# A change to a kernel

A Trainium2 kernel in raw Bass. Each change is traced through the code before it is run; then its result is given, and at the end why.

## The inputs

The reference program's inputs, by name, type and shape:

~~~text
x: float32 [2, 1024, 256]
ctx_1024: float32 [2, 77, 256]
fside_1x16xSxS2_0: float32 [1, 16, 1024, 77]
mask_Bx1x1xS2_ff0: float32 [2, 1, 1, 77]
L0_attn_Wq: float32 [256, 256]
L0_attn_Wk: float32 [256, 256]
L0_attn_Wv: float32 [256, 256]
L0_attn_Wff: float32 [256, 256]
L0_attn_bff: float32 [256]
L0_xattn_Wq: float32 [256, 1024]
L0_xattn_Wk: float32 [256, 1024]
L0_xattn_Wv: float32 [256, 1024]
L0_xattn_Wo: float32 [1024, 256]
L0_xattn_bo: float32 [256]
L0_ffn_ln_g: float32 [256]
L0_ffn_ln_b: float32 [256]
L0_ffn_attn_w: float32 [256, 256]
L0_ffn_attn_b: float32 [256]
L0_ffn_gate_w: float32 [256, 8]
L0_ffn_w1: float32 [8, 256, 1024]
L0_ffn_b1: float32 [8, 1024]
L0_ffn_w2: float32 [8, 1024, 256]
L0_ffn_b2: float32 [8, 256]
L0_ffn_next_w: float32 [256, 256]
L0_ffn_next_b: float32 [256]
L1_attn_adj_rows: int32 [32768]
L1_attn_adj_cols: int32 [32768]
L1_attn_adj_vals: float32 [32768]
L1_attn_wq: float32 [256, 64]
L1_attn_wk: float32 [256, 64]
L1_attn_wv_w: float32 [256, 256]
L1_attn_wv_b: float32 [256]
L1_attn_qkv_w: float32 [256, 1536]
L1_attn_out_w: float32 [512, 256]
L1_attn_out_b: float32 [256]
L1_attn_conv_w: float32 [8, 1, 33, 1]
L1_xattn_Wq: float32 [256, 1024]
L1_xattn_Wk: float32 [256, 1024]
L1_xattn_Wv: float32 [256, 1024]
L1_xattn_Wo: float32 [1024, 256]
L1_ffn_Wg: float32 [8, 256, 256]
L1_ffn_Wu: float32 [8, 256, 256]
L1_ffn_Wd: float32 [8, 256, 256]
L1_ffn_Wr: float32 [256, 8]
L1_ffn_temperature: float32 [1]
~~~

## The kernel

This version passes the check below. Parts that the changes do not touch are left out, as marked.

~~~python
import math
from contextlib import ExitStack
import numpy as np
import concourse.bass as bass
from concourse import mybir
F32 = mybir.dt.float32
F32R = mybir.dt.float32r
BF16 = mybir.dt.bfloat16
I32 = mybir.dt.int32
ALU = mybir.AluOpType
ACT = mybir.ActivationFunctionType
AX = mybir.AxisListType.X
class Signal:
    def __init__(self, sem, raised=0):
        self.sem, self.raised, self.base, self.step = sem, raised, raised, 1
    def up(self):
        self.raised += self.step
        return self.sem, self.step
    def take(self, step):
        self.base, self.step = self.raised, step
# ... lines 21 to 27 left out
    def wait_ge(self, signal, n):
        self.wait_value(signal, signal.base + n * signal.step)
# ... lines 30 to 33 left out
    def step(self, ins, signal=None):
        signal = signal or self.order
        ins.then_inc(*signal.up())
        self.wait_ge(signal, signal.count)
# ... lines 38 to 45 left out
        orders = [self.lasting() for _ in range(5)]
        self.pe, self.dve, self.act, self.pool, self.sp = [
            Engine(e, o) for e, o in zip((nc.tensor, nc.vector, nc.scalar, nc.gpsimd, nc.sync), orders)]
        self.orders = orders
        self.ends, self.stages, self.begin = [], 0, self.lasting()
    def lasting(self, step=1):
        return self.idle.pop(0).take(step)
    def semaphore_for(self, step=1):
# ... lines 54 to 56 left out
    def signals(self, n, step=1):
        return [self.semaphore_for(step) for _ in range(n)]
# ... lines 59 to 81 left out
    def sb(self, c, name, shape, dt=F32):
        self.places[name] = self.nc.sbuf_base
        return c.enter_context(self.nc.sbuf_tensor(name, shape, dt))
    def over(self, name, first, skip, shape, dt=F32R):
        return self.nc.alloc_sbuf_tensor_at(name, shape, dt, offset=self.places[first] + skip)
def mm(pe, o, l, r, first=True, last=True):
    return pe.e.matmul(o, l, r, start=first, stop=last, skip_group_check=True)
def tt(v, o, a, b, op):
    return v.e.tensor_tensor(o, a, b, op)
def ts(v, o, a, s1, s2, op0, op1):
    if op1 is None:
        return v.e.tensor_scalar(o, a, s1, None, op0)
    return v.e.tensor_scalar(o, a, s1, s2, op0, op1)
def sst(v, o, a, s, b, op0, op1):
    return v.e.scalar_tensor_tensor(out=o, in0=a, scalar=s, in1=b, op0=op0, op1=op1)
# ... lines 97 to 104 left out
    for job in jobs:
# ... lines 106 to 112 left out
        self.K = K
        nc, sb = K.nc, K.sb
# ... lines 115 to 169 left out
        ins = ts(v, self.PL[:, 2:3], self.PL[:, 0:1], 64.0, None, ALU.is_lt, None)
# ... lines 171 to 175 left out
        ins = ts(v, self.PL[:, 2:3], self.PL[:, 2:3], 2.0 ** 100, None, ALU.mult, None)
# ... lines 177 to 194 left out
        ins = ts(v, self.GP[:, 1:2], self.PL[:, 0:1], -log4, 95 * log4, ALU.mult, ALU.add)
# ... lines 196 to 258 left out
    def send(self, g, n=1, lots=4):
        for _ in range(n):
            k = self.sent
            if k < 256 and k // 64 < lots:
                self.sent += 1
                g.wait_ge(self.ready_dve, k // 64 + 1)
                g.wait_ge(self.zero_out, 17)
                if k:
                    g.wait_ge(self.added[(k - 1) % 2], (k - 1) // 2 + 1)
                g.e.indirect_dma_start(self.adj, bass.IndirectOffsetOnAxis(ap=self.IXE[:, k:k + 1], axis=0),
                                       self.EE[:, k:k + 1], None,
                                       compute_op=ALU.add).then_inc(*self.added[k % 2].up())
# ... lines 271 to 273 left out
def halves(ap):
    return ap.rearrange("p (c n) -> p c n", c=2)
# ... lines 276 to 287 left out
    SA = K.SA
    for i in range(16):
        before(i)
        ins = v.e.bn_stats(SA[:, i, 0:6], K.X[:, i, :])
    v.step(ins)
    for i in range(16):
        ins = v.e.bn_aggr(SA[:, i, 6:8], SA[:, i, 0:6])
# ... lines 295 to 302 left out
def stage_a(K, block):
    A, X, XT, ident, bank = K.A, K.X, K.XT, K.ident, K.bank
    pe, v, s, g, sp = K.pe, K.dve, K.act, K.pool, K.sp
    c = ExitStack()
    sb = K.sb
# ... lines 308 to 313 left out
    QS = [sb(c, f"a_QS{i}", [128, 2, 1024], F32R) for i in range(3)]
    KS = [sb(c, f"a_KS{i}", [128, 2, 1024], F32R) for i in range(3)]
    HL = K.HL
# ... lines 317 to 319 left out
    WL = [PB[NP - 2 + i][:, 0, :].rearrange("p (k n) -> p k n", k=2) for i in range(2)]
    WP = [sb(c, f"a_{n}", [128, 2, 256]) for n in ("WQ", "WK")]
    WV = sb(c, "a_WV", [128, 2, 256])
# ... lines 323 to 339 left out
    xt_pe, xt_act, prep_pe, prep_act, prep_dve, prepv_pe, prepv_act = K.signals(7)
    smax_pe, smax_dve, mrow_dve, mrow_pe, mt_act, st_pe, st_act, pv_pe = K.signals(8)
    cx_in, ct_pe, ct_act = K.landing(), K.semaphore_for(), K.semaphore_for()
    ou_act, sel_pe, rb_dve, rq_dve, out_pe, out_dve, var_dve, sd_act, norm_done, xn_pe, xn_act = K.signals(11)
# ... lines 344 to 387 left out
        step = 4
# ... lines 389 to 442 left out
    jobs = list(schedule())
    nth = numbered(jobs)
    place, couples, singles = {("edges",): 7}, 0, 0
    for job in jobs:
        if job[0] in ("s", "out") or job[:3] == ("prep", 0, 0) or job == ("scale", 15):
# ... lines 448 to 451 left out
        elif job[0] in ("st", "xt", "prep", "prep_v", "turn", "ctx", "m") or job[0] == "sums":
# ... lines 453 to 455 left out
    for job in jobs:
# ... lines 457 to 468 left out
        for job in jobs:
# ... lines 470 to 582 left out
    def vector(_):
# ... lines 584 to 593 left out
        for job in jobs:
# ... lines 595 to 630 left out
            elif kind == "scale" and a[0] == 15:
# ... lines 632 to 634 left out
                for h in range(2):
                    cols = slice(256 * h, 256 * h + 256)
# ... lines 637 to 658 left out
    def stack(q, k, part):
# ... lines 660 to 664 left out
        S, parts = ((QS, (0, 1, 0)), (KS, (2, 2, 3)))[part % 2]
# ... lines 666 to 668 left out
    def scalar(_):
        s.wait_ge(eps_pool, 1)
        for job in jobs:
# ... lines 672 to 681 left out
            elif kind == "prep":
                b, gi, half, which = a
                cols = slice(half * 512, half * 512 + 512)
# ... lines 685 to 732 left out
            elif kind == "root":
                r, = a
                s.wait_ge(var_dve, r + 1)
                s.e.activation(K.SA[:, ROOTS[r], 9], K.SA[:, ROOTS[r], 7], ACT.Sqrt,
                               bias=K.epsc[:, 0:1]).then_inc(*sd_act.up())
    def gpsimd(_):
        g.step(g.e.memset(ident[:, :], 0.0))
        g.step(g.e.affine_select(out=ident[:, :], in_=ident[:, :], compare_op=ALU.not_equal, fill=1.0, base=0,
                                 pattern=[[-1, 128]], channel_multiplier=1), ident_pool)
# ... lines 742 to 748 left out
        g.step(g.e.affine_select(out=sel[:, :].rearrange("p (a b) -> p a b", a=4),
                                 in_=sel[:, :].rearrange("p (a b) -> p a b", a=4),
                                 compare_op=ALU.not_equal, fill=1.0, base=-16, pattern=[[-32, 4], [0, 32]],
                                 channel_multiplier=1), sel_pool)
        for job in jobs:
# ... lines 754 to 791 left out
        for job in jobs:
# ... lines 793 to 848 left out
class Weights:
    def __init__(self, K, WQ, WK, WV=None, WO=None):
        self.WQ, self.WK, self.WV, self.WO = WQ, WK, WV, WO
        self.wq_in, self.wk_in, self.wv_in, self.wo_in = [K.lasting(16) for _ in range(4)]
    def load(self, sp, A, which, name):
        if which in "qk":
            W, landed = (self.WQ, self.wq_in) if which == "q" else (self.WK, self.wk_in)
            for k in range(2):
                dma(sp, W[k], A[name][128 * k:128 * k + 128, :]).then_inc(*landed.up())
        else:
            W, landed = (self.WV, self.wv_in) if which == "v" else (self.WO, self.wo_in)
            dma(sp, W, A[name].rearrange("(c p) n -> p c n", p=128)).then_inc(*landed.up())
def stage_ctx(K, block, pre, scale, W, gate=None):
    A, X, XT, CT, bank = K.A, K.X, K.XT, K.CT, K.bank
    pe, v, s, g, sp = K.pe, K.dve, K.act, K.pool, K.sp
# ... lines 864 to 866 left out
    def sb(c, name, shape, area=None):
        if first:
            return K.sb(c, name, shape)
        area = area or ROOM
        size = 4 * math.prod(shape[1:])
        area[1] += -(-size // 32) * 32
        return K.over(name, area[0], area[1] - -(-size // 32) * 32, shape, F32)
# ... lines 874 to 903 left out
    wo_pe, y_dve, yb_dve, bm_pool, xt_pe, xt_act, xl_dve, var_dve, sd_act = K.signals(9)
# ... lines 905 to 983 left out
    jobs = list(schedule())
    nth = numbered(jobs)
    place, n = {}, 0
    for job in jobs:
        if job[0] in ("k", "wt", "vt"):
# ... lines 989 to 1004 left out
        for job in jobs:
# ... lines 1006 to 1119 left out
    def vector(_):
        K.behind(v)
        for job in jobs:
# ... lines 1123 to 1201 left out
            elif kind == "xt" and first:
                i, = a
                cols = slice(128 * i, 128 * i + 128)
# ... lines 1205 to 1218 left out
        for job in jobs:
# ... lines 1220 to 1290 left out
        for job in jobs:
# ... lines 1292 to 1305 left out
    def sync(_):
        def bias(*tiles):
# ... lines 1308 to 1319 left out
        for job in jobs:
# ... lines 1321 to 1343 left out
def stage_c(K, block):
    A, X, XT, ident, bank = K.A, K.X, K.XT, K.ident, K.bank
    pe, v, s, g, sp = K.pe, K.dve, K.act, K.pool, K.sp
    E = K.edges
    c = ExitStack()
    sb = K.sb
# ... lines 1350 to 1370 left out
    XH = [K.coarse[:, k, :] for k in range(2)]
# ... lines 1372 to 1384 left out
    wo_pe, wo_dve, var_dve, sd_act, norm_done, stat_dve, xt_pe, xt_act = K.signals(8)
    W = 32
# ... lines 1387 to 1514 left out
    jobs = list(schedule())
# ... lines 1516 to 1523 left out
    def tensor(_):
# ... lines 1525 to 1529 left out
        def product(w, P, bk, src):
            b = P // 8
            pe.wait_ge(ws_dve, 2 * P + 2 - w)
            if b:
                pe.wait_ge(fine_in, 2 if P > 8 else 1)
            fine = WVF if P > 8 else WOF
            high, low = WS[w]
            parts = [(W, part, k) for k in range(2) for W, part in (
# ... lines 1538 to 1541 left out
        for job in jobs:
            kind, *a = job
            if kind == "prep_k":
                P, half = a
# ... lines 1546 to 1549 left out
                product(1, P, bk, src).then_inc(*k_pe.up())
# ... lines 1551 to 1560 left out
            elif kind == "s":
                w, j = a
                P = w // 2
                kh, qt = divmod(j, 4)
                pe.wait_ge(qh_act, w + 1)
                pe.wait_ge(kh_act, 2 * P + kh + 1)
# ... lines 1567 to 1579 left out
            elif kind == "st":
                w, kt = a
                P, t = w // 2, 8 * w + kt
                bk = 2 + 2 * (t % 2)
                cols = slice(kt * 128, kt * 128 + 128)
                pe.wait_ge(ql_dve, w + 1)
                pe.wait_ge(kl_dve, 2 * P + kt // 4 + 1)
# ... lines 1587 to 1661 left out
    def vector(_):
        K.behind(v)
        for job in jobs:
            kind, *a = job
            if kind == "fine":
                P, w = a
                v.wait_ge(ws_act, 2 * P + 2 - w)
# ... lines 1669 to 1671 left out
            elif kind == "prep_k":
                P, half = a
                cols = slice(half * 512, half * 512 + 512)
                v.wait_ge(kh_act, nth[job])
                tt(v, KL[P % 2][:, cols], bank(prep_bank(P, True)), KH[P % 2][:, cols].bitcast(F32), ALU.subtract).then_inc(*kl_dve.up())
            elif kind == "prep_q":
                w, = a
                v.wait_ge(qh_act, w + 1)
                tt(v, QL[w % 3][:, :], bank(prep_bank(w // 2, False)), QH[w % 3][:, :].bitcast(F32), ALU.subtract).then_inc(*ql_dve.up())
# ... lines 1681 to 1725 left out
            elif kind == "out":
# ... lines 1727 to 1733 left out
                if t >= 7:
                    ins.then_inc(*var_dve.up())
            elif kind == "root":
                r, = a
                v.wait_ge(sd_act, r + 1)
                v.step(v.e.reciprocal(K.SA[:, ROOTS[r], 8], K.SA[:, ROOTS[r], 9]))
            elif kind == "norm":
# ... lines 1741 to 1743 left out
                v.step(v.e.bn_stats(K.SA[:, t, 0:6], X[:, t, :]))
                v.e.bn_aggr(K.SA[:, t, 6:8], K.SA[:, t, 0:6]).then_inc(*stat_dve.up())
    def scalar(_):
        K.behind(s)
        for job in jobs:
            kind, *a = job
            if kind == "coarse":
                P, w = a
                if P and w:
                    s.wait_ge(k_pe, 2 * P)
                elif P:
                    s.wait_ge(q_pe, 2 * P)
                if P % 8 == 1:
                    s.wait_ge(v_pe, 16 * (P // 8 + 1))
                for k in range(2):
                    ins = s.e.copy(WS[w][0][:, k, :], weight(w, P, k))
                ins.then_inc(*ws_act.up())
            elif kind == "prep_k":
                P, half = a
                cols = slice(half * 512, half * 512 + 512)
                s.wait_ge(k_pe, nth[job])
                if P > 1:
                    s.wait_ge(st_pe, 16 * (P - 1))
                s.e.copy(KH[P % 2][:, cols], bank(prep_bank(P, True))).then_inc(*kh_act.up())
            elif kind == "prep_q":
# ... lines 1769 to 1772 left out
                s.e.copy(QH[w % 3][:, :], bank(prep_bank(w // 2, False))).then_inc(*qh_act.up())
# ... lines 1774 to 1782 left out
            elif kind == "turn_ou":
                w, = a
                b, u = divmod(w, 16)
                p, qh = divmod(u, 2)
# ... lines 1787 to 1791 left out
                s.e.copy(OT[:, p, qh * 512:qh * 512 + 512], bank(6)).then_inc(*ou_act.up())
            elif kind == "sum" and not direct(a[0]):
# ... lines 1794 to 1797 left out
                s.e.copy(SR[:, :], bank(7)).then_inc(*sr_act.up())
            elif kind == "turn_x":
# ... lines 1800 to 1805 left out
                s.e.copy(halves(K.LS[:, kt % 4, :]), halves(bank(x_bank(b, kt))[:, 0:256])).then_inc(*xv_act.up())
            elif kind == "prep_v":
# ... lines 1808 to 1811 left out
                s.e.copy(VV[:, kt, 0:512], bank(2 + 2 * (kt % 2))).then_inc(*v_act.up())
            elif kind == "root":
                r, = a
                s.wait_ge(var_dve, r + 1)
                s.e.activation(K.SA[:, ROOTS[r], 9], K.SA[:, ROOTS[r], 7], ACT.Sqrt,
                               bias=K.epsc[:, 0:1]).then_inc(*sd_act.up())
            elif kind == "turn":
                t, = a
                s.wait_ge(xt_pe, t + 1)
                s.e.copy(XT[:, :, t * 128:t * 128 + 128], halves(bank(turn_bank(t))[:, 0:256])).then_inc(*xt_act.up())
    def gpsimd(_):
# ... lines 1823 to 1826 left out
        for job in jobs:
            kind, *a = job
            if kind == "send":
                E.send(g, a[0])
# ... lines 1831 to 1836 left out
            elif kind == "scale":
                w, = a
                b, u = divmod(w, 16)
                p, qh = divmod(u, 2)
# ... lines 1841 to 1847 left out
    def sync(_):
        K.behind(sp)
        for job in jobs:
# ... lines 1851 to 1887 left out
            elif kind == "recip":
# ... lines 1889 to 1894 left out
                for h in range(2):
                    dma(sp, RB[w % 2][64 * h:64 * h + 64, :],
                        rdram[64 * h:64 * h + 64, :].rearrange("p k -> (p k)").rearrange("(o n) -> o n", o=1).broadcast_to(
# ... lines 1898 to 1900 left out
def row(K, name, n=256):
    return K.A[name].rearrange("(o d) -> o d", o=1).broadcast_to([128, n])
class Consts:
    def __init__(self, K):
        self.CR = K.over("f_CR", "LS", 0, [84, 128], F32)
        self.AW = K.over("f_AW", "LS", 512, [128, 2, 256], F32)
        self.cr_in, self.aw_in = K.lasting(16), K.lasting(16)
    def load(self, sp, A):
        for place, name in ((slice(0, 64), "L0_ffn_b1"), (slice(64, 80), "L0_ffn_b2")):
            dma(sp, self.CR[place, :], A[name].rearrange("e (f p) -> (e f) p", p=128)).then_inc(*self.cr_in.up())
        for place, name in ((slice(80, 82), "L0_ffn_ln_g"), (slice(82, 84), "L0_ffn_ln_b")):
            dma(sp, self.CR[place, :], A[name].rearrange("(f p) -> f p", p=128)).then_inc(*self.cr_in.up())
        dma(sp, self.AW[:, :, :], A["L0_ffn_attn_w"].rearrange("(c p) n -> p c n", p=128)).then_inc(*self.aw_in.up())
def stage_f(K, block):
    A, X, XT, bank = K.A, K.X, K.XT, K.bank
# ... lines 1916 to 1929 stand in the diff
    CR, AW = K.consts.CR, K.consts.AW
    cr_in, aw_in = K.consts.cr_in, K.consts.aw_in
    rows_in, nw_in, ahead_in = [K.landing() for _ in range(3)]
# ... lines 1933 to 1944 stand in the diff
        for i in range(20):
            if i < 16:
                yield "turn", i
            if 2 <= i < 18:
# ... lines 1949 to 1975 stand in the diff
        pe.e.transpose(bank(0)[:, 0:84], CR[:, :], K.ident[0:84, 0:84]).then_inc(*cc_pe.up())
        for job in jobs:
            kind, *a = job
            if kind == "turn":
                i, = a
                pe.wait_ge(n_dve, i + 1)
# ... lines 1982 to 1984 left out
            elif kind == "a":
                t, = a
                bk = 4 + t % 2
                pe.wait_ge(nt_act, 2 * (t + 1))
                pe.wait_ge(aw_in, 1)
                if t > 1:
                    pe.wait_ge(a_dve, t - 1)
                mm(pe, bank(bk)[:, 0:256], XT[:, 0, 128 * t:128 * t + 128], AW[:, 0, :], True, False)
# ... lines 1993 to 2042 stand in the diff
    def vector(_):
        K.behind(v)
        def norm(i):
            if i > 3:
                v.wait_ge(nt_pe, i - 3)
            standard(K, v, i, TN[:, i % 4, :]).then_inc(*n_dve.up())
        def normed(n):
            standard(K, v, tiles[n], X[:, tiles[n], :]).then_inc(*x_dve.up())
        v.wait_ge(sd_act, 1)
        v.step(v.e.reciprocal(SA[:, :, 8], SA[:, :, 9]))
# ... lines 2053 to 2055 left out
        v.e.tensor_copy(CC[:, :], bank(0)[:, 0:84]).then_inc(*cc_dve.up())
        norm(3)
        for job in jobs:
            kind, *a = job
            if kind == "a":
                t, = a
                v.wait_ge(a_pe, t + 1)
# ... lines 2063 to 2084 stand in the diff
                if r:
# ... lines 2086 to 2117 stand in the diff
        v.wait_ge(xt_act, 16)
        for m in range(2):
            ins = landmarks(m, 6, 8)
        ins.then_inc(*xl_dve.up())
    def landmarks(m, first, last):
        a, b = 8 * m + first, 8 * m + last
        return v.e.tensor_reduce(K.ahead.XL[:, :, 8 * a:8 * b],
                                 XT[:, :, 128 * a:128 * b].rearrange("p c (m l) -> p c m l", l=16), AX, ALU.add)
    def scalar(_):
        K.behind(s)
        s.e.activation(SA[:, :, 9], SA[:, :, 7], ACT.Sqrt, bias=K.epsc[:, 0:1]).then_inc(*sd_act.up())
        s.wait_ge(cc_dve, 1)
        for job in jobs:
            kind, *a = job
            if kind == "turn":
                i, = a
                s.wait_ge(nt_pe, i + 1)
                for k in range(2):
                    s.e.activation(XT[:, k, i * 128:i * 128 + 128], bank(2 + i % 2)[:, 128 * k:128 * k + 128], ACT.Identity,
                                   bias=CC[:, 82 + k:83 + k], scale=CC[:, 80 + k:81 + k]).then_inc(*nt_act.up())
# ... lines 2138 to 2157 stand in the diff
                s.wait_ge(var_dve, r + 1)
                s.e.activation(by_half[:, :, es, 9], by_half[:, :, es, 7], ACT.Sqrt, bias=K.epsc[:, 0:1]).then_inc(*root_act.up())
            elif kind == "xt":
                n, = a
                i = tiles[n]
                s.wait_ge(xt_pe, n + 1)
# ... lines 2164 to 2170 stand in the diff
            dma(sp, W, A[name].rearrange("(c p) n -> p c n", p=128)).then_inc(*landed.up())
        dma(sp, AB[:, :], row(K, "L0_ffn_attn_b")).then_inc(*rows_in.up())
# ... lines 2173 to 2180 stand in the diff
            if e == 3:
                K.ahead.load(sp, A, ahead_in)
    K.run(block, tensor, vector, scalar, gpsimd, sync)
    c.close()
class Ahead:
    def __init__(self, K, c):
        sb = K.sb
# ... lines 2188 to 2195 left out
        self.K = K
    def load(self, sp, A, landed):
        for name, W in (("L1_attn_qkv_w", self.WA[:, :, :]), ("L1_attn_wv_w", self.WVW[:, :, :]),
                        ("L1_attn_out_w", self.WOUT[:, :, :]), ("L1_attn_wq", self.WQK[:, :, 0:64]),
                        ("L1_attn_wk", self.WQK[:, :, 64:128])):
            dma(sp, W, A[name].rearrange("(c p) n -> p c n", p=128)).then_inc(*landed.up())
# ... lines 2202 to 2204 left out
def stage_d(K, block, W1, tiles):
    A, X, XT, bank = K.A, K.X, K.XT, K.bank
    pe, v, s, g, sp = K.pe, K.dve, K.act, K.pool, K.sp
    adj = K.edges.adj
# ... lines 2209 to 2212 left out
    sb = K.sb
    VV = sb(c, "d_VV", [128, 8, 512])
    EN = sb(c, "d_EN", [128, 16, 256])
# ... lines 2216 to 2224 left out
    M = {n: sb(c2, "d_" + n, [128, 4, 64]) for n in ("AT", "z", "zT", "xzT", "t", "I4", "W3", "W2")}
# ... lines 2226 to 2234 left out
    WQ, WK, WV, WO = tiles
# ... lines 2236 to 2242 left out
    wt_pe, wt_act, wt_dve, l_pe, l_act, lb_dve, fill_pool, i4_dve, bo_pool = K.signals(9)
    a2_pe, a2s_dve, a2e_act, a2_dve, col_pe, rm_dve, rmt_pe, inv_dve, sc_pe, sc_dve, at_pe, at_dve, z0_dve = K.signals(13)
    xz_pe, xzT_pe, xzT_act, t7_dve, p15_pe, t15_dve, p13_pe, t13_dve, z_pe, zT_pe, z_dve, zT_act = K.signals(12)
    v_pe, v_act, m_pe, m_act, b_pe, b_dve = K.signals(6)
    r3_pe, m3_dve, e3_act, r3_dve, t3_pe, t3_act, w3_pe, w3_dve = K.signals(8)
    r1_pe, s1_dve, e1_act, p1_dve, t1_pe, a1_act, w2_pe, w2_dve = K.signals(8)
    o_pe, o_act, o_dve, e_pe, eb_dve, en_dve, en_pool, et_pe, et_act = K.signals(9)
    q_pe, q_act, adj_pe, ar_dve, x2_dve = K.signals(5)
    mx_dve, mxt_pe, neg_dve, bc_pe, bc_dve, ex_act, tot_pe, al_dve = K.signals(8)
# ... lines 2252 to 2330 left out
    jobs = list(schedule())
    nth = numbered(jobs)
    place, n = {}, 4
    for job in jobs:
        if job[0] in ("wt", "v", "m", "b", "s3", "t3", "w3", "s1", "t1", "o"):
# ... lines 2336 to 2338 left out
        elif job[0] in ("e", "et", "qk", "adj"):
# ... lines 2340 to 2344 left out
    def tensor(_):
# ... lines 2346 to 2350 left out
        def product(o, left, right, done):
            for p in range(4):
                for h in range(2):
                    rows = slice(64 * h, 64 * h + 64)
                    ins = mm(pe, o[rows, p, :], left[rows, p, :], right[rows, p, :])
            ins.then_inc(*done.up())
        for job in jobs:
# ... lines 2358 to 2510 left out
            elif kind == "o":
# ... lines 2512 to 2526 left out
                ins.then_inc(*o_pe.up())
                free[bk] = [(o_dve if p % 2 else o_act, nth[job] // 2 if p % 2 else (nth[job] + 1) // 2)]
            elif kind == "e":
# ... lines 2530 to 2533 left out
                pe.wait_ge(o_dve, 2 * (i // 4 + 1))
# ... lines 2535 to 2567 left out
    def vector(_):
# ... lines 2569 to 2571 left out
        for h in range(2):
            rows = slice(64 * h, 64 * h + 64)
            v.e.tensor_copy(M["I4"][rows, :, :],
                            K.ident[rows, 64 * h:64 * h + 64].unsqueeze(1).broadcast_to([64, 4, 64])).then_inc(*i4_dve.up())
        for job in jobs:
# ... lines 2577 to 2677 left out
                v.e.tensor_copy(M["W2"][:, :, :], low(2)).then_inc(*w2_dve.up())
# ... lines 2679 to 2716 left out
        for job in jobs:
# ... lines 2718 to 2815 left out
class Gate:
    def __init__(self, K, EN, VB, al):
        self.K, self.EN, self.VB, self.al, self.SG = K, EN, VB, al, K.LS
        self.NM = K.stt[:, 0, 0:4]
    def signals(self):
        K = self.K
        self.sig_act, self.sq_act, self.dif_dve, self.mul_dve, self.mul_pool, self.mix_dve, self.mix_stat = K.signals(7)
        self.sd_act, self.rs_dve, self.x_act, self.x_dve, self.xt_pe, self.xt_act = K.signals(6)
    def mixed(self, engine, i):
        engine.wait_ge(self.mul_pool if i % 2 else self.mul_dve, i // 2 + 1)
    def vector(self, n):
        v, EN, X, SA, al = self.K.dve, self.EN, self.K.X, self.K.SA, self.al
# ... lines 2828 to 2847 left out
    def roots_dve(self, r):
        v, SA = self.K.dve, self.K.SA
# ... lines 2850 to 2865 left out
    def roots_act(self, r):
        s, SA = self.K.act, self.K.SA
# ... lines 2868 to 2871 left out
        s, X = self.K.act, self.K.X
# ... lines 2873 to 2892 left out
class Experts:
    def __init__(self, K, tiles):
        WQ, WK, WV, WO = [t[:, :, :].rearrange("p a n -> p (a n)") for t in tiles]
# ... lines 2896 to 2915 left out
def stage_h(K, block, out):
    A, X, XT, SA, bank = K.A, K.X, K.XT, K.SA, K.bank
    pe, v, s, g, sp = K.pe, K.dve, K.act, K.pool, K.sp
    Q = K.experts
    c = ExitStack()
    sb = K.sb
    WH = sb(c, "h_WH", [128, 8, 3, 2, 256], F32R)
    WL = sb(c, "h_WL", [128, 8, 3, 2, 256], F32R)
    XH = [sb(c, f"h_XH{i}", [128, 2, 512], F32R) for i in range(2)]
    XLo = [sb(c, f"h_XL{i}", [128, 2, 512], F32R) for i in range(2)]
    HH = [sb(c, f"h_HH{i}", [128, 2, 512], F32R) for i in range(2)]
    HL = [sb(c, f"h_HL{i}", [128, 2, 512], F32R) for i in range(2)]
# ... lines 2928 to 2936 left out
    up_pe, silu_act, pr_dve, hh_act, hl_dve, down_pe, acc_dve = K.signals(7)
    var_dve, sd_act, nm_dve, x_dve, x_act = K.signals(5)
# ... lines 2939 to 2971 left out
    jobs = list(schedule())
# ... lines 2973 to 2975 left out
    def tensor(_):
        K.behind(pe)
        for job in jobs:
# ... lines 2979 to 2981 left out
            elif kind == "up":
                n, = a
                tb, e = divmod(n, 8)
                for i in range(2):
                    for w in range(2):
# ... lines 2987 to 2991 left out
                        parts = [(W, x, k) for k in range(2) for W, x in ((WH, XH), (WL, XH), (WH, XLo))]
# ... lines 2993 to 2995 left out
            elif kind == "down":
# ... lines 2997 to 3000 left out
                for i in range(4):
# ... lines 3002 to 3005 left out
                    parts = [(h, W, k) for k in range(2) for h, W in ((HH, WH), (HH, WL), (HL, WH))]
# ... lines 3007 to 3044 left out
        for job in jobs:
# ... lines 3046 to 3110 left out
    def scalar(_):
        K.behind(s)
        for job in jobs:
# ... lines 3114 to 3141 left out
            elif kind == "norm":
# ... lines 3143 to 3145 left out
                s.e.activation(SA[:, tiles.start:tiles.stop, 9], SA[:, tiles.start:tiles.stop, 7], ACT.Sqrt,
                               bias=K.epsc[:, 0:1]).then_inc(*sd_act.up())
# ... lines 3148 to 3155 left out
        g.step(g.e.affine_select(out=LT[:, :, :], in_=LT[:, :, :], compare_op=ALU.is_ge, fill=1.0, base=0, pattern=[[-1, 8], [1, 8]],
                          channel_multiplier=0), lt_pool)
# ... lines 3158 to 3171 left out
def build(nc, A, out):
    with ExitStack() as ctx:
        K = Kernel(nc, ctx, A)
        PS = ctx.enter_context(nc.psum_tensor("PS", [128, 4096], F32))
        K.bank = lambda i, n=1: PS[:, 512 * i:512 * (i + n)]
        K.X = K.sb(ctx, "X", [128, 16, 256])
        K.XT = K.sb(ctx, "XT", [128, 2, 2048])
        K.ident = K.sb(ctx, "ident", [128, 128])
        K.epsc = K.sb(ctx, "epsc", [128, 1])
        K.onesf = K.sb(ctx, "onesf", [128, 128])
        K.ZB = K.sb(ctx, "ZB", [128, 256])
        K.stt = K.sb(ctx, "stt", [128, 4, 16])
        K.LS = K.sb(ctx, "LS", [128, 4, 256])
        K.SA = K.sb(ctx, "SA", [128, 16, 10])
        K.CT = K.sb(ctx, "CT", [128, 2, 154])
        K.EE = K.sb(ctx, "e_EE", [128, 256])
        K.IXE = K.sb(ctx, "e_IX", [128, 256], I32)
        parts = ExitStack()
        K.HL = [K.sb(parts, f"a_{n}", [128, 1024], F32R) for n in ("QH", "QL", "KH", "KL")]
        QH, QL, KH, KL = [t[:, :].bitcast(F32) for t in K.HL]
        K.W0 = Weights(K, (QH, QL), (KH, KL))
        ectx = ExitStack()
        K.edges = Edges(K, ectx)
        with nc.Block() as block:
# ... lines 3196 to 3209 left out
            WQ, WK, WV = [K.sb(last, "g_" + n, [128, 2, 1024]) for n in ("WQ", "WK", "WV")]
            WO = K.sb(last, "g_WO", [128, 8, 256])
            W1 = Weights(K, (WQ[:, 0, :], WQ[:, 1, :]), (WK[:, 0, :], WK[:, 1, :]), WV[:, :, :], WO[:, :, :])
# ... lines 3213 to 3224 left out
def kernel(**inputs):
# ... lines 3226 to 3229 left out
    for name in inputs:
        if name in _UNUSED:
            continue
        if name == "L1_attn_conv_w":
# ... lines 3234 to 3239 left out
            A["conv_toeplitz"] = nc.dram_tensor("in_conv", a.shape, F32, kind="ExternalInput").ap()
# ... lines 3241 to 3249 left out
        A[key] = nc.dram_tensor(f"in_{key}", a.shape, mybir.dt.from_np(a.dtype), kind="ExternalInput").ap()
# ... lines 3251 to 3254 left out
~~~

## The check

Each version is built for the chip and then run in the instruction-level simulator with its race detector on. The run must end, and the outputs must be finite and agree with the reference within bounds. A version can fail by a data race, a semaphore race, a deadlock, NaN or inf, wrong values, a read of memory that it has not written, or a refusal by the build. The simulator fills memory that was never written with NaN and refuses most reads of bytes that still belong to an earlier tile.

## Change 1, to the kernel above

~~~diff
--- before.py
+++ after.py
@@ -1916,14 +1916,24 @@
     pe, v, s, g, sp = K.pe, K.dve, K.act, K.pool, K.sp
     c = ExitStack()
     sb = K.sb
-    GT = sb(c, "f_GT", [128, 2, 2048])
-    NW = sb(c, "f_NW", [128, 2, 256])
+    GH = sb(c, "f_GH", [128, 2, 2048], F32R)
+    GL = sb(c, "f_GL", [128, 2, 2048], F32R)
     AB = sb(c, "f_AB", [128, 256])
     NBB = sb(c, "f_NB", [128, 256])
     W1 = [sb(c, f"f_W1{i}", [128, 2, 1024]) for i in range(2)]
     W2 = [sb(c, f"f_W2{i}", [128, 8, 256]) for i in range(2)]
-    HT = [sb(c, f"f_HT{i}", [128, 8, 256]) for i in range(2)]
-    YT = [sb(c, f"f_YT{i}", [128, 2, 256]) for i in range(2)]
+    W1L = [K.over(f"f_W1L{i}", f"f_W1{i}", 0, [128, 2, 1024]) for i in range(2)]
+    W2L = [K.over(f"f_W2L{i}", f"f_W2{i}", 0, [128, 8, 256]) for i in range(2)]
+    W1H = [K.over(f"f_W1H{i}", "a_QH", 8192 * i, [128, 2, 1024]) for i in range(2)]
+    W2H = [K.over(f"f_W2H{i}", "a_QH", 16384 + 8192 * i, [128, 8, 256]) for i in range(2)]
+    NW = sb(c, "f_NW", [128, 2, 256])
+    NWL = K.over("f_NWL", "f_NW", 0, [128, 2, 256])
+    NWH = sb(c, "f_NWH", [128, 2, 256], F32R)
+    HT = [sb(c, f"f_HT{i}", [128, 2, 256]) for i in range(4)]
+    HTL = [K.over(f"f_HTL{i}", f"f_HT{i}", 0, [128, 2, 256]) for i in range(4)]
+    HTH = [sb(c, f"f_HTH{i}", [128, 2, 256], F32R) for i in range(4)]
+    YTH = [sb(c, f"f_YTH{i}", [128, 2, 256], F32R) for i in range(2)]
+    YTL = [sb(c, f"f_YTL{i}", [128, 2, 256], F32R) for i in range(2)]
     TN = sb(c, "f_TN", [128, 4, 256])
     TM = sb(c, "f_TM", [128, 4, 256])
     CC = sb(c, "f_CC", [128, 84])
@@ -1933,12 +1943,14 @@
     w1_in = [K.landing() for _ in range(2)]
     w2_in = [K.landing() for _ in range(2)]
     cc_pe, cc_dve, sd_act, n_dve, nt_pe, nt_act = K.signals(6)
-    a_pe, a_dve, at_dve, gt_pe, gt_act = K.signals(5)
-    h_pe, h_act, y_pe, y_dve, o_pe, o_dve, gelu_act, sum_dve = K.signals(8)
+    a_pe, a_dve, at_pool, gt_pe, gt_act, gl_dve = K.signals(6)
+    w1h_act, w1l_dve, w2h_act, w2l_pool, nwh_act, nwl_dve = K.signals(6)
+    h_pe, h_act, hh_act, hl_dve, y_pe, yh_dve, yl_dve, o_pe, o_dve, gelu_act, sum_dve = K.signals(11)
     var_dve, root_act, x_dve, xt_pe, xt_act, xl_dve = K.signals(6)
-    gt_pair = [GT[:, k, :].rearrange("p (m t) -> p m t", m=2) for k in range(2)]
+    gt_pair = [[G[:, k, :].rearrange("p (m t) -> p m t", m=2) for k in range(2)] for G in (GH, GL)]
     SA = K.SA
     by_half = SA[:, :, :].rearrange("p (m e) n -> p m e n", m=2)
+    x_pair = X[:, :, :].rearrange("p (m e) d -> p m e d", m=2)
     tiles = [e + 8 * m for e in range(8) for m in range(2)]
     LATE = (slice(0, 6), slice(6, 8))
     def schedule():
@@ -1949,27 +1961,38 @@
                 yield "a", i - 2
             if i >= 4:
                 yield "turn_g", i - 4
-        for e in range(8):
-            n = 0
-            for f in range(8):
-                yield "h", e, f
-                if e == 7:
-                    yield "xt", f
-            for d in range(2):
-                yield "y", e, d
-                if e == 7:
-                    yield "xt", 8 + 2 * d
-                    yield "xt", 9 + 2 * d
-            if e == 6:
+            if i in (8, 12):
+                yield "split1", 0, i // 4 - 2
+            if i == 16:
+                yield "split_n",
+        for P in range(34):
+            e, p = divmod(P, 4)
+            if P < 32:
+                yield "h", P
+                if p < 2:
+                    yield "split2", e, p
+                elif e < 7:
+                    yield "split1", e + 1, p - 2
+            if P == 32:
+                yield "marks", 0
+            if P >= 2:
+                yield "y", P - 2
+            if P == 33:
+                yield "marks", 1
+            if p == 2 and e:
+                yield "o", e - 1
+            if P == 26:
                 yield "root", 0
-            for m in range(2):
-                yield "o", e, m
+            if 29 <= P < 33:
+                for n in range(3):
+                    yield "xt", 3 * (P - 29) + n
+        yield "o", 7
         yield "root", 1
         for n in range(12, 16):
             yield "xt", n
     jobs = list(schedule())
     def xt_bank(n):
-        return 7 if n < 12 else (7, 0, 1, 2)[n - 12]
+        return (0, 1)[n % 2] if n > 13 else 7 if n < 3 else (3, 4)[n % 2]
     def tensor(_):
         K.behind(pe)
         pe.wait_ge(cr_in, 4)
@@ -1993,50 +2016,63 @@
                 mm(pe, bank(bk)[:, 0:256], XT[:, 1, 128 * t:128 * t + 128], AW[:, 1, :], False, True).then_inc(*a_pe.up())
             elif kind == "turn_g":
                 t, = a
-                pe.wait_ge(at_dve, t + 1)
+                pe.wait_ge(at_pool, t + 1)
                 if t > 1:
-                    pe.wait_ge(gt_act, t - 1)
+                    pe.wait_ge(gl_dve, t - 1)
                 transposed(K, pe, TM, t % 4, 6 + t % 2, gt_pe)
             elif kind == "h":
-                e, f = a
-                bk = f % 3
-                n = 8 * e + f
-                pe.wait_ge(w1_in[e % 2], e // 2 + 1)
-                pe.wait_ge(gt_act, 16)
+                P, = a
+                e, p = divmod(P, 4)
+                pe.wait_ge(w1l_dve, 2 * e + p // 2 + 1)
+                pe.wait_ge(gl_dve, 16)
                 pe.wait_ge(cc_dve, 1)
-                if f > 2:
-                    pe.wait_ge(h_act, n - 2)
-                elif e:
-                    pe.wait_ge(h_act, 8 * (e - 1) + (6 + f if f < 2 else 5) + 1)
-                for k in range(2):
-                    ins = mm(pe, bank(bk)[:, 0:256].rearrange("p (m t) -> p m t", m=2), W1[e % 2][:, k, 128 * f:128 * f + 128],
-                             gt_pair[k][:, :, 128 * e:128 * e + 128], k == 0, k == 1)
-                ins.then_inc(*h_pe.up())
+                for f in (2 * p, 2 * p + 1):
+                    n = 8 * e + f
+                    if n > 2:
+                        pe.wait_ge(h_act, n - 2)
+                    parts = [(W, G, k) for k in range(2) for W, G in ((W1H, 0), (W1L, 0), (W1H, 1))]
+                    for q, (W, G, k) in enumerate(parts):
+                        ins = mm(pe, bank(n % 3)[:, 0:256].rearrange("p (m t) -> p m t", m=2),
+                                 W[e % 2][:, k, 128 * f:128 * f + 128], gt_pair[G][k][:, :, 128 * e:128 * e + 128], q == 0, q == 5)
+                    ins.then_inc(*h_pe.up())
             elif kind == "y":
-                e, d = a
-                pe.wait_ge(w2_in[e % 2], e // 2 + 1)
-                if e:
-                    pe.wait_ge(y_dve, 2 * e - 1 + d)
-                for f in range(8):
-                    pe.wait_ge(h_act, 8 * e + f + 1)
-                    ins = mm(pe, bank(3 + d)[:, 0:256], W2[e % 2][:, f, 128 * d:128 * d + 128], HT[e % 2][:, f, :], f == 0, f == 7)
+                P, = a
+                e, p = divmod(P, 4)
+                pe.wait_ge(w2l_pool, 2 * e + p // 2 + 1)
+                pe.wait_ge(hl_dve, P + 1)
+                if e > 1:
+                    pe.wait_ge(yl_dve, 2 * (e - 1))
+                for d in range(2):
+                    parts = [(W, h, j) for j in range(2) for W, h in ((W2H, HTH), (W2L, HTH), (W2H, HTL))]
+                    for q, (W, h, j) in enumerate(parts):
+                        ins = mm(pe, bank(3 + d + 2 * (e % 2))[:, 0:256], W[e % 2][:, 2 * p + j, 128 * d:128 * d + 128],
+                                 h[P % 4][:, j, :], p == 0 and q == 0, p == 3 and q == 5)
                 ins.then_inc(*y_pe.up())
             elif kind == "o":
-                e, m = a
-                pe.wait_ge(y_dve, 2 * (e + 1))
-                pe.wait_ge(nw_in, 1)
+                e, = a
+                pe.wait_ge(yl_dve, 2 * (e + 1))
+                pe.wait_ge(nwl_dve, 1)
                 if e:
-                    pe.wait_ge(o_dve, 2 * e - 1 + m)
-                for k in range(2):
-                    ins = mm(pe, bank(5 + m)[:, 0:256], YT[e % 2][:, k, 128 * m:128 * m + 128], NW[:, k, :], k == 0, k == 1)
+                    pe.wait_ge(o_dve, e)
+                if e == 6:
+                    pe.wait_ge(xt_act, 3)
+                for m in range(2):
+                    parts = [(y, N, k) for k in range(2) for y, N in ((YTH, NWH), (YTH, NWL), (YTL, NWH))]
+                    for q, (y, N, k) in enumerate(parts):
+                        ins = mm(pe, bank(7)[:, 256 * m:256 * m + 256], y[e % 2][:, k, 128 * m:128 * m + 128], N[:, k, :],
+                                 q == 0, q == 5)
                 ins.then_inc(*o_pe.up())
             elif kind == "xt":
                 n, = a
                 pe.wait_ge(x_dve, n + 1)
-                if n < 13:
-                    pe.wait_ge(gt_act, 16)
+                if n < 3:
+                    pe.wait_ge(o_dve, 6)
                     if n:
                         pe.wait_ge(xt_act, n)
+                elif n < 14:
+                    pe.wait_ge(yl_dve, 14)
+                    if n > 4:
+                        pe.wait_ge(xt_act, n - 1)
                 else:
                     pe.wait_ge(h_act, 64)
                 transposed(K, pe, X, tiles[n], xt_bank(n), xt_pe)
@@ -2063,22 +2099,46 @@
                 if t > 3:
                     v.wait_ge(gt_pe, t - 3)
                 tt(v, TM[:, t % 4, :], bank(4 + t % 2)[:, 0:256], X[:, t, :], ALU.add).then_inc(*a_dve.up())
-                v.wait_ge(a_dve, t + 1)
-                v.wait_ge(rows_in, 2)
-                tt(v, TM[:, t % 4, :], TM[:, t % 4, :], AB[:, :], ALU.add).then_inc(*at_dve.up())
                 if t + 4 < 16:
                     norm(t + 4)
+            elif kind == "turn_g":
+                t, = a
+                v.wait_ge(gt_act, t + 1)
+                tt(v, GL[:, :, t * 128:t * 128 + 128], halves(bank(6 + t % 2)[:, 0:256]),
+                   GH[:, :, t * 128:t * 128 + 128].bitcast(F32), ALU.subtract).then_inc(*gl_dve.up())
+            elif kind == "split1":
+                e, i = a
+                cols = slice(512 * i, 512 * i + 512)
+                v.wait_ge(w1h_act, 2 * e + i + 1)
+                tt(v, W1L[e % 2][:, :, cols], W1[e % 2][:, :, cols], W1H[e % 2][:, :, cols].bitcast(F32),
+                   ALU.subtract).then_inc(*w1l_dve.up())
+            elif kind == "split_n":
+                v.wait_ge(nwh_act, 1)
+                tt(v, NWL[:, :, :], NW[:, :, :], NWH[:, :, :].bitcast(F32), ALU.subtract).then_inc(*nwl_dve.up())
+            elif kind == "h":
+                P, = a
+                v.wait_ge(hh_act, P + 1)
+                tt(v, HTL[P % 4][:, :, :], HT[P % 4][:, :, :], HTH[P % 4][:, :, :].bitcast(F32),
+                   ALU.subtract).then_inc(*hl_dve.up())
             elif kind == "y":
-                e, d = a
-                v.wait_ge(y_pe, 2 * e + d + 1)
-                if e > 1:
-                    v.wait_ge(o_pe, 2 * (e - 1))
-                ts(v, YT[e % 2][:, d, :], bank(3 + d)[:, 0:256], CC[:, 64 + 2 * e + d:65 + 2 * e + d], None, ALU.add,
-                   None).then_inc(*y_dve.up())
-                if e == 7 and d == 0:
-                    for m in range(2):
-                        v.wait_ge(xt_act, 10)
-                        landmarks(m, 0, 5)
+                P, = a
+                e, p = divmod(P, 4)
+                if p == 3:
+                    v.wait_ge(y_pe, P + 1)
+                    if e > 1:
+                        v.wait_ge(o_pe, e - 1)
+                    for d in range(2):
+                        by, bias = bank(3 + d + 2 * (e % 2))[:, 0:256], CC[:, 64 + 2 * e + d:65 + 2 * e + d]
+                        ts(v, YTH[e % 2][:, d, :], by, bias, None, ALU.add, None).then_inc(*yh_dve.up())
+                    for d in range(2):
+                        by, bias = bank(3 + d + 2 * (e % 2))[:, 0:256], CC[:, 64 + 2 * e + d:65 + 2 * e + d]
+                        v.wait_ge(yh_dve, 2 * e + d + 1)
+                        sst(v, YTL[e % 2][:, d, :], by, bias, YTH[e % 2][:, d, :].bitcast(F32), ALU.add,
+                            ALU.subtract).then_inc(*yl_dve.up())
+            elif kind == "marks":
+                m, = a
+                v.wait_ge(xt_act, 10)
+                landmarks(m, 0, 5)
             elif kind == "root":
                 r, = a
                 es = LATE[r]
@@ -2086,32 +2146,31 @@
                     v.step(v.e.bn_aggr(SA[:, 15, 6:8], SA[:, 15, 0:6]), var_dve)
                 v.wait_ge(root_act, r + 1)
                 v.step(v.e.reciprocal(by_half[:, :, es, 8], by_half[:, :, es, 9]))
-                for n in range(12 if r else 0, 16 if r else 6):
+                for n in range(12 if r else 0, 16 if r else 3):
                     normed(n)
-            elif kind == "h":
-                e, f = a
-                if e == 7 and f < 6:
-                    normed(6 + f)
+            elif kind == "xt":
+                n, = a
+                if n < 9:
+                    normed(3 + n)
             elif kind == "o":
-                e, m = a
-                i = e + 8 * m
-                n = 2 * e + m
-                tm = TM[:, i % 4, :]
-                v.wait_ge(o_pe, n + 1)
+                e, = a
+                pair = TM[:, 2 * (e % 2):2 * (e % 2) + 2, :]
+                v.wait_ge(o_pe, e + 1)
                 v.wait_ge(gt_pe, 16)
-                if m:
-                    v.wait_ge(sum_dve, n)
-                elif e > 3:
-                    v.wait_ge(sum_dve, 2 * (e - 3))
-                tt(v, tm, bank(5 + m)[:, 0:256], NBB[:, :], ALU.add).then_inc(*o_dve.up())
-                v.wait_ge(gelu_act, n + 1)
-                tt(v, X[:, i, :], X[:, i, :], tm, ALU.add).then_inc(*sum_dve.up())
-                v.wait_ge(sum_dve, n + 1)
-                v.step(v.e.bn_stats(SA[:, i, 0:6], X[:, i, :]))
-                if n < 15:
-                    ins = v.e.bn_aggr(SA[:, i, 6:8], SA[:, i, 0:6])
-                    if n == 11:
-                        ins.then_inc(*var_dve.up())
+                if e > 1:
+                    v.wait_ge(sum_dve, e - 1)
+                tt(v, pair, halves(bank(7)), NBB[:, :].unsqueeze(1).broadcast_to([128, 2, 256]), ALU.add).then_inc(*o_dve.up())
+                v.wait_ge(gelu_act, e + 1)
+                tt(v, x_pair[:, :, e, :], x_pair[:, :, e, :], pair, ALU.add).then_inc(*sum_dve.up())
+                v.wait_ge(sum_dve, e + 1)
+                for i in (e, e + 8):
+                    ins = v.e.bn_stats(SA[:, i, 0:6], X[:, i, :])
+                v.step(ins)
+                for i in (e, e + 8):
+                    if i < 15:
+                        ins = v.e.bn_aggr(SA[:, i, 6:8], SA[:, i, 0:6])
+                if e == 5:
+                    ins.then_inc(*var_dve.up())
         v.wait_ge(xt_act, 12)
         for m in range(2):
             landmarks(m, 5, 6)
@@ -2138,20 +2197,37 @@
             elif kind == "turn_g":
                 t, = a
                 s.wait_ge(gt_pe, t + 1)
-                s.e.copy(GT[:, :, t * 128:t * 128 + 128], halves(bank(6 + t % 2)[:, 0:256])).then_inc(*gt_act.up())
+                s.e.copy(GH[:, :, t * 128:t * 128 + 128], halves(bank(6 + t % 2)[:, 0:256])).then_inc(*gt_act.up())
+            elif kind == "split1":
+                e, i = a
+                cols = slice(512 * i, 512 * i + 512)
+                s.wait_ge(w1_in[e % 2], e // 2 + 1)
+                s.e.copy(W1H[e % 2][:, :, cols], W1[e % 2][:, :, cols]).then_inc(*w1h_act.up())
+            elif kind == "split2":
+                e, i = a
+                fs = slice(4 * i, 4 * i + 4)
+                s.wait_ge(w2_in[e % 2], e // 2 + 1)
+                s.e.copy(W2H[e % 2][:, fs, :], W2[e % 2][:, fs, :]).then_inc(*w2h_act.up())
+            elif kind == "split_n":
+                s.wait_ge(nw_in, 1)
+                s.e.copy(NWH[:, :, :], NW[:, :, :]).then_inc(*nwh_act.up())
             elif kind == "h":
-                e, f = a
-                n = 8 * e + f
-                s.wait_ge(h_pe, n + 1)
-                if e > 1:
-                    s.wait_ge(y_pe, 2 * (e - 1))
-                s.e.activation(HT[e % 2][:, f, :], bank(f % 3)[:, 0:256], ACT.Gelu,
-                               bias=CC[:, 8 * e + f:8 * e + f + 1]).then_inc(*h_act.up())
+                P, = a
+                e, p = divmod(P, 4)
+                for j in range(2):
+                    n = 2 * P + j
+                    s.wait_ge(h_pe, n + 1)
+                    if P > 3:
+                        s.wait_ge(y_pe, P - 3)
+                    s.e.activation(HT[P % 4][:, j, :], bank(n % 3)[:, 0:256], ACT.Gelu,
+                                   bias=CC[:, n:n + 1]).then_inc(*h_act.up())
+                s.wait_ge(h_act, 2 * P + 2)
+                s.e.copy(HTH[P % 4][:, :, :], HT[P % 4][:, :, :]).then_inc(*hh_act.up())
             elif kind == "o":
-                e, m = a
-                i = e + 8 * m
-                s.wait_ge(o_dve, 2 * e + m + 1)
-                s.e.activation(TM[:, i % 4, :], TM[:, i % 4, :], ACT.Gelu).then_inc(*gelu_act.up())
+                e, = a
+                pair = TM[:, 2 * (e % 2):2 * (e % 2) + 2, :]
+                s.wait_ge(o_dve, e + 1)
+                s.e.activation(pair, pair, ACT.Gelu).then_inc(*gelu_act.up())
             elif kind == "root":
                 r, = a
                 es = LATE[r]
@@ -2164,7 +2240,23 @@
                 s.e.copy(XT[:, :, i * 128:i * 128 + 128], halves(bank(xt_bank(n))[:, 0:256])).then_inc(*xt_act.up())
     def gpsimd(_):
         K.behind(g)
-        K.edges.send(g, 44)
+        for job in jobs:
+            kind, *a = job
+            if kind == "a":
+                t, = a
+                tm = TM[:, t % 4, :]
+                g.wait_ge(rows_in, 2)
+                g.wait_ge(a_dve, t + 1)
+                tt(g, tm, tm, AB[:, :], ALU.add).then_inc(*at_pool.up())
+                K.edges.send(g, 1)
+            elif kind == "split2":
+                e, i = a
+                fs = slice(4 * i, 4 * i + 4)
+                g.wait_ge(w2h_act, 2 * e + i + 1)
+                tt(g, W2L[e % 2][:, fs, :], W2[e % 2][:, fs, :], W2H[e % 2][:, fs, :].bitcast(F32),
+                   ALU.subtract).then_inc(*w2l_pool.up())
+            elif kind == "y" and a[0] < 28:
+                K.edges.send(g, 1)
     def sync(_):
         K.behind(sp)
         def load(name, W, landed):
@@ -2173,8 +2265,10 @@
         dma(sp, NBB[:, :], row(K, "L0_ffn_next_b")).then_inc(*rows_in.up())
         for e in range(8):
             if e > 1:
-                sp.wait_ge(y_pe, 2 * (e - 1))
+                sp.wait_ge(h_pe, 8 * (e - 1))
             dma(sp, W1[e % 2][:, :, :], A["L0_ffn_w1"][e].rearrange("(c p) n -> p c n", p=128)).then_inc(*w1_in[e % 2].up())
+            if e > 1:
+                sp.wait_ge(y_pe, 4 * (e - 1))
             dma(sp, W2[e % 2][:, :, :], A["L0_ffn_w2"][e].rearrange("(c p) n -> p c n", p=128)).then_inc(*w2_in[e % 2].up())
             if e == 1:
                 load("L0_ffn_next_w", NW[:, :, :], nw_in)
~~~

### Trace

1. The hunks in order.
 - Allocation: GT becomes GH/GL (F32R). W1L, W2L, NWL and HTL overlay their sources. W1H/W2H overlay 32 KiB from `a_QH`. NWH, HTH, YTH and YTL are new; HT becomes four [128,2,256] tiles.
 - Signals: at_pool, gl_dve, the w1/w2/nw split signals, hh_act, hl_dve, yh_dve, yl_dve; `x_pair`.
 - Schedule: pairs P of f blocks, y two steps behind, `marks`, one `o` per expert, a new `xt_bank`.
 - PE: three-product h, y and o; y banks 3–6, o in bank 7, xt in 7, 3/4, 0/1.
 - DVE: GL, W1L, NWL, HTL and YT splits; paired `o`; moved `normed`.
 - ACT: high copies, paired gelu.
 - Pool: the AB add, W2L, sends spread out. SP: W1 reload gated by h_pe, W2 by y_pe.

2. Overlay at `a_QH`. W1H spans 0–16384 and W2H spans 16384–32768. The four HL tiles are 4 KiB each, so only 16 KiB is theirs. What lies after? The later g_WQ, g_WK, g_WV (8 KiB each) and g_WO (8 KiB) total 32768 bytes, which fits a region reserved there once `parts` is closed. The lines that close it and place the calls are left out, so this cannot be confirmed. In stage f the printed sends read EE and IXE, allocated before HL and so below it.

3. Space. GH/GL add 16 KiB, NWH 2, the YT pair 4, and the HT set 0 (16 before, 8+8 now): 22 KiB in all. The sizes in Ahead are left out, so no total can be formed.

4. Prologue, TM. DVE a(t) writes TM[t%4] after `gt_pe, t - 3`. Pool waits `a_dve, t + 1`, adds AB, and raises at_pool; PE waits `at_pool, t + 1`. At t=4, DVE needs gt_pe 1, which follows at_pool 1, so the slot is free.
 The removed DVE wait on rows_in also covered NBB, read later by `o`. Is it still covered? Pool waits rows_in 2 before at_pool, PE waits at_pool 16 before gt_pe 16, and DVE `o` has `v.wait_ge(gt_pe, 16)`. Covered.

5. GH/GL. ACT copies bank 6+t%2 and raises gt_act; DVE waits `gt_act, t + 1` before reading the same bank, so the two readers never overlap. PE refills for t=2 after gl_dve 1, and for t=15 after gl_dve 14, which is tile 13 in the same bank. DVE turn_g(i-4) at trip i needs a Pool add of an earlier trip, so no cycle appears.

6. W1 splits. Trips i=8 and 12 give (0,0) and (0,1); afterwards P=2,3 give (1,0),(1,1), up to P=27 giving (7,1). w1h_act reaches 2e+i+1 in that order. DVE writes W1L over W1 elementwise in place, after ACT has read. PE h needs `2 * e + p // 2 + 1`: p=0,1 use f 0–3, columns 0–511, which is split 0.
 Reload for e=2 waits h_pe 8, when all of expert 0 is read; e=7 waits 48. ACT's rewrite of W1H waits w1_in, which follows that DMA, hence PE's reads. SP also waits y_pe 4(e-1) before the W2 load and then h_pe 8e for the next W1. The split (e+1,0) at P=4e+2 comes after those products are issued. No deadlock.

7. W2 splits. ACT waits w2_in, Pool waits `w2h_act, 2 * e + i + 1`, and PE y waits w2l_pool. For e=2 the load needs y_pe 4, and y 3 is issued at P=5, before split2(2,0) at P=8. The Pool operands are all SBUF. The Pool sends come to 16 + 28 = 44, the removed constant.

8. h pairs. Bank n%3 waits h_act n-2: n=3 needs 1, n=63 needs 61. HT[P%4] waits `y_pe, P - 3`: P=4 needs y 0, issued at P=2. The ACT copy to HTH waits `h_act, 2 * P + 2`, and DVE writes HTL over HT after hh_act. y P waits hl_dve P+1, so both parts and their overlay are complete. Column n=2P+j equals 8e+f.

9. y accumulation. Banks 3/4 for even e, 5/6 for odd. Start is at p==0,q==0 and stop at p==3,q==5, with one open group per bank; h goes to 0–2 and cannot clear their bits. e=2 waits yl_dve 2, expert 0. The Trainium skill's PSUM page says `first_mm` clears the whole bank's bits, so the disjoint banks matter. Prologue uses of 3–6 are closed by nt_act 32, at_pool 16 and gl_dve 16.
 `sst` reads one PSUM tensor and one SBUF tensor, within that page's limit of one PSUM input for VectorE. YTH[e%2] waits o_pe e-1, so expert e-2 is finished.

10. o in bank 7. Group m=0 ends at q==5 before m=1 starts in columns 256–511. Does the second start lose the first result? The page says bits are cleared, not data, and m=0 adds nothing more. Closed. Refill waits o_dve e. DVE reuses the TM pair after sum_dve e-1, and gelu is ordered by o_dve and gelu_act. NWL waits nwh_act, PE waits nwl_dve; nw is loaded at e==1 before any reload wait.

11. Tail norms and turns. var_dve rises on tile 13 at e==5; root 0 at P=26 follows o 5. normed 0–2 come there, 3–11 at xt 0–8, 12–15 at root 1: sixteen. xt 0–2 use bank 7 after o_dve 6, and o 6 at P=30 waits xt_act 3, which were issued at P=29. xt 3–13 use 4/3 after yl_dve 14, expert 6, while expert 7 is in 5/6. xt 5 waits xt_act 4, so xt 3 is out. xt 14 and 15 use banks 0/1 after h_act 64.
 At e==7 the aggregate of tile 15 is left to root 1, as its step there does.

12. `marks` 0 at P=32 blocks DVE on xt_act 10 before y 30. Could xt 9, issued after y 30 on PE, need DVE work held behind marks? y 30 needs hl_dve 31 (done at P=30) and yl_dve 12. xt 9 needs x_dve 10, which normed 9 gave at P=31's xt 6, and xt_act 8. ACT waits only on xt_pe there. So xt_act 10 arrives and the block ends. Ten turned tiles are experts 0–4 of both halves, what `landmarks(m, 0, 5)` reads.

13. New operand types. Each matmul operand in h, y and o is F32R written by a copy or subtraction whose output is F32R. Each in-place subtract has identical shape and bytes, so the 2-port overlap warning, which concerns partial overlap, does not bite.

14. Weighing. No fault was found in banks, slots or counts. The riskiest new access is W1L/W2L in place with DMA reload, closed by `sp.wait_ge(h_pe, 8 * (e - 1))` and `sp.wait_ge(y_pe, 4 * (e - 1))`. The remaining doubt is the 32 KiB overlay and the space total, both resting on left-out lines. The forecast is a pass.

Verdict before the run: it passes the check (chance of passing: 79 in 100).

### Result

The version passed the check. It also gave the right result on a Trainium2 chip.

## Why change 1 passed

A near version failed with a data race:

~~~text
PsumBankConflict: PSUM bank conflict (core 0): Activation READ(PS) and the earlier PE WRITE(PS) both use PSUM bank 7, partitions 0-31, and nothing orders them: the earlier instruction is PE instruction #7246 and engine Activation is only synchronized with PE instructions through #7244.
Prior Instruction I-18958 :  PE Matmult out=[dt.float32@PS_set+3712:[[4096, 128], [1, 128]]] in=[dt.float32@ident_set:[[128, 128], [1, 128]], dt.float32@X_set+2176:[[4096, 128], [1, 128]]] start_tensor_calc=True stop_tensor_calc=True is_transpose=True tile_size=(128, 128) tile_position=(0, 0)  update:S[s107]++1
[cut]
~~~

From that version to this one:

~~~diff
--- before.py
+++ after.py
@@ -2055,4 +2055,6 @@
                 if e:
                     pe.wait_ge(o_dve, e)
+                if e == 6:
+                    pe.wait_ge(xt_act, 3)
                 for m in range(2):
                     parts = [(y, N, k) for k in range(2) for y, N in ((YTH, NWH), (YTH, NWL), (YTL, NWH))]
@@ -2064,8 +2066,11 @@
                 n, = a
                 pe.wait_ge(x_dve, n + 1)
-                if n < 14:
+                if n < 3:
+                    pe.wait_ge(o_dve, 6)
+                    if n:
+                        pe.wait_ge(xt_act, n)
+                elif n < 14:
                     pe.wait_ge(yl_dve, 14)
-                    pe.wait_ge(o_dve, 6)
-                    if n > 1:
+                    if n > 4:
                         pe.wait_ge(xt_act, n - 1)
                 else:
~~~

The tightest spot is bank 7, where turns 0 to 2 of X and the `o` products follow one another. `xt_bank` puts n=0, 1 and 2 there. ACT copies each turn out, so PE may write the next only after that copy. The lines `if n:` / `pe.wait_ge(xt_act, n)` ensure this: n=1 waits for one copy, n=2 for two. At e==6, `pe.wait_ge(xt_act, 3)` keeps `o` 6 from writing bank 7 while copy 2 still reads it.

The near version waited `xt_act` n-1 only `if n > 1`, so n=1 waited for no copy and n=2 for one. Its message fits n=1. The PE write reads X at 2176 = 8·256 + 128, the second half of tile 8, which is `tiles[1]`. It lands at 3712 = 7·512 + 128, in bank 7. ACT is synchronized only through #7244, the write is #7246, and the reader is likely the copy of turn 0.

The deciding rule comes from the message and the Trainium skill's PSUM page: two engines must not access one bank and quadrant at once, even at different addresses. The missing wait at `o` 6 is a second gap by the code; the message does not name it.

The trace in hindsight. Step 11 decided it, and only in part. It closes `o` 6 against copy 2 with xt_act 3, but for turns 0 to 2 it gives just "after o_dve 6" and never cites `pe.wait_ge(xt_act, n)`, the line the near version lacked between turns.

Step 13 is false: "written by a copy or subtraction". YTH is written by `ts` with `ALU.add`, a bias add, into an F32R tile.

Steps 2 and 3 rested on left-out lines. The pass settles both for this build: the 32 KiB overlay from `a_QH` and the 22 KiB of growth were accepted, and the result was also right on the chip.

To carry over. When successive PE writes move into one shared PSUM bank, check for every index, the second one included, that the write waits for the other engine's read of the previous contents, and check the next user of that bank too.
